# A change to a kernel

A Trainium2 kernel in raw Bass. Each change is traced through the code before it is run; then its result is given, and at the end why.

## The inputs

From the reference program:

~~~python
kernel_name = 'mk_macaron_d1_jaxref_r8_71a774'
~~~

The reference program's inputs, by name, type and shape:

~~~text
L0_attn_x: float32 [2, 2048, 256]
L0_attn_conv_w: float32 [3, 256, 192]
L0_attn_conv_b: float32 [192]
L0_attn_wq: float32 [64, 8, 64]
L0_attn_bq: float32 [8, 64]
L0_attn_wk: float32 [64, 8, 64]
L0_attn_bk: float32 [8, 64]
L0_attn_wv: float32 [64, 8, 64]
L0_attn_bv: float32 [8, 64]
L0_attn_wo: float32 [8, 64, 64]
L0_attn_bo: float32 [64]
L0_attn_proj_w: float32 [64, 256]
L0_attn_proj_b: float32 [256]
L0_ffn_gate_up_proj: float32 [8, 352, 256]
L0_ffn_down_proj: float32 [8, 256, 176]
L0_ffn_router_w: float32 [8, 256]
~~~

## The kernel

This version passes the check below. Parts that the changes do not touch are left out, as marked.

~~~python
from contextlib import ExitStack
import numpy as np
import concourse.bass as bass
from concourse import mybir
ALU = mybir.AluOpType
ACT = mybir.ActivationFunctionType
AX = mybir.AxisListType
F32 = mybir.dt.float32
F32R = mybir.dt.float32r
BF16 = mybir.dt.bfloat16
I32 = mybir.dt.int32
P = 128
BATCH, SEQ, D = 2, 2048, 256
TOKENS = BATCH * SEQ
TILES = TOKENS // P
DC = D // P
E, TOPK = 8, 2
H = 176
GU = 2 * H
HW = H // 2
HC = ((0, HW), (HW, HW))
EW = DC * GU + 2 * D
SLOT_TILES = (TOPK * TOKENS + E * (P - 1)) // P
SLOT_TILES += SLOT_TILES % 2
# ... lines 25 to 30 stand in the diff
GROUPS = TILES // GROUP
BATCHED = 4
EPS = 1e-5
# ... lines 34 to 53 stand in the diff
    with ctx:
        def sb(name, shape, dt=F32):
            return ctx.enter_context(nc.sbuf_tensor(name, shape, dt))
        def pb(name, banks):
            return ctx.enter_context(nc.psum_tensor(name, [P, 512 * banks], F32))
        def sem(name):
            return ctx.enter_context(nc.semaphore(name))
        x_sb = sb("x_sb", [P, TILES * D])
        h_ring = sb("h_ring", [P, GROUP, D])
# ... lines 63 to 75 stand in the diff
        ident_bf = sb("ident_bf", [P, P], BF16)
        before_bf = sb("before_bf", [P, P], BF16)
# ... lines 78 to 84 left out
        zeros = sb("zeros", [P, TILES * E])
        keep = sb("keep", [P, TILES])
        stats = sb("stats", [P, GROUP, 6])
        mv = sb("mv", [P, GROUP, 2])
# ... lines 89 to 106 stand in the diff
        eadj = sb("eadj", [P, E])
        slot = sb("slot", [P, TOPK, TILES])
# ... lines 109 to 152 stand in the diff
        F = pb("F", 1)
        SS = pb("SS", 2)
        G = pb("G", 1)
        loaded = sem("loaded")
        made = sem("made")
# ... lines 158 to 165 stand in the diff
        last = {n: sem(f"last_{n}") for n in "g0 g1 g2 g3 combined gate".split()}
        x_in = [sem(f"x_in{g}") for g in range(GROUPS)]
        R = [dict() for _ in range(2)]
        for L in range(2):
            for n in ("logits", "picked", "diff", "expd", "counted", "tiles", "lanes", "numbered", "tabled", "table", "gate_pool",
                      "staged", "g0", "g1", "g2", "g3", "rowsT", "rowsT_hi", "rowsT_lo", "gu", "silu",
                      "hid", "hidT", "hidT_hi", "hidT_lo",
# ... lines 173 to 186 stand in the diff
        out_rows = out.rearrange("b s d -> (b s) d").rearrange("(i p) d -> p i d", p=P)
        x_view = x_sb[:, :].rearrange("p (i d) -> p i d", d=D)
        w_view = w_lo[:, :].rearrange("p (e n) -> p e n", n=EW)
# ... lines 190 to 204 stand in the diff
            if not isinstance(n, int) or n > 0:
                eng.wait_ge(sem, n)
        FIRST_TURN, LOOP_FROM, LOOP_TO, LAST_TURN = -PRE - 1, 4, TILES - PRE - 1, TILES + POST
        def turns(eng, turn, chain=None, per=0):
            for i in range(FIRST_TURN, LOOP_FROM):
                turn(i, i % 2)
            with eng.Fori(0, (LOOP_TO - LOOP_FROM) // 2) as j:
                if chain:
                    chain.enter(j, per)
                for u in range(2):
                    turn(LOOP_FROM + 2 * j + u, u)
            if chain:
                chain.leave((LOOP_TO - LOOP_FROM) // 2)
            for i in range(LOOP_TO, LAST_TURN):
                turn(i, i % 2)
# ... lines 220 to 228 left out
        def is_tile(s):
# ... lines 230 to 235 stand in the diff
        @block.sync
        def _(sp):
# ... lines 238 to 258 left out
            def store_y(L):
# ... lines 260 to 262 left out
                with sp.Fori(0, SLOT_TILES // RING) as j:
                    for u in range(RING):
                        sp.wait_ge(r["y_sb"], RING * j + u + 1 + 2)
                        sp.dma_start(y_dram[bass.ds((RING * j + u) * P, P), :], y_sb[:, u, :]
                                     ).then_inc(r[f"st{u}"], 16)
                for u in range(RING):
# ... lines 269 to 274 stand in the diff
            store_second()
# ... lines 276 to 285 left out
        def _(pool):
            made_n = [0]
            def const_step(ins):
                ins.then_inc(made, 1)
                made_n[0] += 1
                pool.wait_ge(made, made_n[0])
# ... lines 292 to 305 left out
            const_step(pool.memset(keep[:, :], 1.0))
# ... lines 307 to 319 stand in the diff
                    for p in range(2):
                        pool.wait_ge(r["tiles"], 2 * j + p + 1)
                        for k in range(TOPK):
                            ins = pool.tensor_tensor(
# ... lines 324 to 351 left out
                        pool.sem_inc(z["gate"], 1)
# ... lines 353 to 357 left out
            def attention():
                t = T
                def turn(i, u):
# ... lines 361 to 366 left out
                    if there(b):
# ... lines 368 to 370 left out
                        pool.wait_ge(t["stage"], b + 1)
                        pool.sem_inc(t["gate"], 1)
                        for k in range(TOPK):
                            pool.indirect_dma_start(
# ... lines 375 to 381 stand in the diff
            end_phase(pool, 1)
# ... lines 383 to 392 left out
        def _(a):
            def experts(r):
                a.sem_inc(r["rowsT_hi"], 2)
                a.sem_inc(r["hidT_hi"], 2)
                a.sem_inc(r["y_sb"], 2)
# ... lines 398 to 426 left out
            def attention():
                t = T
                def turn(i, u):
# ... lines 430 to 452 stand in the diff
                        after(a, t["logits"], b)
                        a.activation(hT_sb[:, 0, :], A[:, D:2 * D], ACT.Copy).then_inc(t["hrT_sb"], 1)
                    if there(i + 1):
# ... lines 456 to 458 left out
                        for h in range(NH):
                            e = a.activation(pr[:, q, h, :], SS[:, h * P:(h + 1) * P], ACT.Exp,
# ... lines 461 to 467 stand in the diff
                a.preload_act_table(ACT.Copy)
                with a.Fori(0, TILES // 2) as j:
                    for p in range(2):
                        a.wait_ge(first["transposed"], 2 * j + p + 1)
# ... lines 472 to 474 left out
                a.activation(wtmp[:, 0, :], wtmp[:, 1, :], ACT.Exp).then_inc(r["expd"], 1)
# ... lines 476 to 482 stand in the diff
            experts(R[0])
# ... lines 484 to 491 left out
        def _(v):
            st = Steps(v, dve)
# ... lines 494 to 497 left out
            v.wait_ge(const, 3)
            v.tensor_scalar(erank[:, :], iota_f[:, 0:E], -float(E), None, ALU.add).then_inc(const, 1)
            v.tensor_scalar(number[:, :], iota_f[:, 0:TILES], float(P), part_f[:, 0:1], ALU.mult, ALU.add
# ... lines 501 to 519 stand in the diff
                    for u in range(GROUP):
                        st.did(v.bn_stats(stats[:, u, :], x_tile(GROUP * g + u)))
                    st.wait()
                    v.sem_inc(passed_dve, 1)
                    for u in range(GROUP):
                        st.did(v.bn_aggr(mv[:, u, :], stats[:, u, :]))
# ... lines 526 to 532 stand in the diff
                        if g:
                            v.wait_ge(first["transposed"], GROUP * (g - 1) + u + 1)
                        v.tensor_scalar(h_ring[:, u, :], x_tile(GROUP * g + u), mv[:, u, 0:1],
                                        rstd[:, u:u + 1], ALU.subtract, ALU.mult).then_inc(first["normed"], 1)
            def add_experts(z, t, q, rows_in):
                v.wait_ge(z[f"g{q}"], rows_in)
                for k in range(TOPK):
                    st.did(v.scalar_tensor_tensor(out=x_tile(t), in0=yg[:, q, k, :], scalar=wts[:, k, bass.ds(t, 1)],
                                                  in1=x_tile(t), op0=ALU.mult, op1=ALU.add))
                    st.wait()
                v.sem_inc(z["combined"], 1)
            def last_sum():
                v.sem_inc(last["combined"], PAIRS)
# ... lines 546 to 551 left out
            def route(L, from_psum):
# ... lines 553 to 603 left out
                with v.Fori(0, TILES // BATCHED // 2) as j:
                    for p in range(2):
                        v.wait_ge(r["tabled"], 2 * j + p + 1)
                        at = bass.ds((2 * j + p) * BATCHED, BATCHED)
                        for where, onehot, width, done in ((stile, tile_oh, SLOT_TILES, "tiles"),
                                                           (slane, lane_oh, P, "lanes")):
                            for k in range(TOPK):
                                ins = v.tensor_tensor(
# ... lines 612 to 628 left out
                v.sem_inc(r["hid"], 2)
                v.sem_inc(r["rowsT_lo"], 2)
                v.sem_inc(r["hidT_lo"], 2)
# ... lines 632 to 653 left out
            def attention():
                t = T
                def stats_of(b, col):
                    st.did(v.bn_stats(stats[:, col, :], x_tile(b)))
                    st.wait()
                    v.sem_inc(passed_dve, 1)
                    st.did(v.bn_aggr(mv4[:, col, :], stats[:, col, :]))
                def turn(i, u):
                    if there(i):
                        v.wait_ge(t["exp"], i + 1)
# ... lines 664 to 696 stand in the diff
                        st.did(v.tensor_reduce(nmax[:, q, :], SS[:, :].rearrange("p (h s) -> p h s", s=P), AX.X,
# ... lines 698 to 728 stand in the diff
                        v.tensor_copy(lg[:, bass.ds(b, 1), :].rearrange("p a e -> p (a e)"), G[:, P:P + E]
# ... lines 730 to 739 stand in the diff
            route(0, True)
# ... lines 741 to 751 left out
        def _(pe):
            held_regs = [pe.alloc_register(f"weights_held{u}") for u in range(2)]
            next_regs = [pe.alloc_register(f"weights_next{u}") for u in range(RING)]
            def weights_vo():
# ... lines 756 to 762 stand in the diff
                    pe.wait_ge(z["normed"], t + 1)
# ... lines 764 to 768 left out
                def logits(p, t):
# ... lines 770 to 801 left out
            def experts(r):
# ... lines 803 to 865 left out
                with pe.Fori(0, ROUNDS) as j:
                    at = [held(reg) for reg in held_regs + next_regs]
# ... lines 868 to 873 left out
                at = [held(reg) for reg in held_regs + next_regs]
                for u in range(2, 2 + RING):
                    s = RING * ROUNDS + u
# ... lines 877 to 914 stand in the diff
                            x = pe.transpose(CC[:, h * P:(h + 1) * P], pr[:, u, h, :], ident[:, :])
                        x.then_inc(t["prT"], 1)
# ... lines 917 to 923 stand in the diff
                        x.then_inc(t["xT"], 1)
                    if there(i - POST):
                        b, q = i - POST, (u + POST) % 2
# ... lines 927 to 969 stand in the diff
            pe.wait_ge(const, 5)
            first_router()
# ... lines 972 to 978 stand in the diff
            weights_vo()
            pe.wait_ge(const, 6)
# ... lines 981 to 986 left out
def kernel(**inputs):
# ... lines 988 to 990 left out
    from concourse.bass_utils import run_bass_kernel_spmd as _run
# ... lines 992 to 998 stand in the diff
        "wvT": _np.concatenate([a["L0_attn_wv"].transpose(2, 1, 0), a["L0_attn_bv"].T.reshape(KD, NH, 1)], 2),
# ... lines 1000 to 1021 left out
~~~

## The check

Each version is built for the chip and then run in the instruction-level simulator with its race detector on. The run must end, and the outputs must be finite and agree with the reference within bounds. A version can fail by a data race, a semaphore race, a deadlock, NaN or inf, wrong values, a read of memory that it has not written, or a refusal by the build. The simulator fills memory that was never written with NaN and refuses most reads of bytes that still belong to an earlier tile.

## Change 1, to the kernel above

~~~diff
--- before.py
+++ after.py
@@ -25,6 +25,9 @@
 TAPS, W = 3, 64
 NH, KD = 8, 64
 SCALE = float(KD) ** -0.5
+CW = TAPS * 3 * W + W
+V_AT = TAPS * 2 * W
+V_END = TAPS * 3 * W
 HEAD_AT = [4 * (h % 2) + h // 2 for h in range(NH)]
 PRE, POST = 5, 3
 GROUP = 8
@@ -34,20 +37,41 @@
 MAGIC = 12582912.0
 RSQRT_SEED = float(0x5F3759DF)
 MASKED = -1e9
+class Overlay:
+    def __init__(self, tensor):
+        self.tensor, self.at = tensor, 0
+    def take(self, rows, n, width):
+        first, self.at = self.at, self.at + n * width
+        return self.tensor[0:rows, first:self.at].rearrange("p (n w) -> p n w", w=width)
 class Steps:
-    def __init__(self, eng, sem):
-        self.eng, self.sem, self.n, self.loop = eng, sem, 0, 0
+    def __init__(self, eng, sem, gate=None):
+        self.eng, self.sem, self.gate, self.n, self.loop = eng, sem, gate, 0, 0
     def did(self, instruction):
         instruction.then_inc(self.sem, 1)
         self.n += 1
     def wait(self):
         self.eng.wait_ge(self.sem, self.loop + self.n)
+        if self.gate:
+            self.eng.sem_inc(self.gate, 1)
     def enter(self, var, per_round):
         self.n0, self.per_round = self.n, per_round
         self.loop = var * per_round
     def leave(self, rounds):
         assert self.n == self.n0 + self.per_round, (self.n - self.n0, self.per_round)
         self.n, self.loop = self.n0 + rounds * self.per_round, 0
+NEWTON = 1 + 3 * 4
+def newton(eng, st, va, g, t):
+    st.did(eng.tensor_scalar(g.bitcast(I32), va.bitcast(I32), -0.5, RSQRT_SEED, ALU.mult, ALU.add))
+    st.wait()
+    for _ in range(3):
+        st.did(eng.tensor_tensor(t, g, g, ALU.mult))
+        st.wait()
+        st.did(eng.tensor_tensor(t, t, va, ALU.mult))
+        st.wait()
+        st.did(eng.tensor_scalar(t, t, -0.5, 1.5, ALU.mult, ALU.add))
+        st.wait()
+        st.did(eng.tensor_tensor(g, g, t, ALU.mult))
+        st.wait()
 def macaron_kernel(nc, x, conv_w, conv_b, wq, wk, wvT, wo, bq, bk, bo, proj_w, proj_b, gupT, dpT, rwT,
                    out, h_dram, y_dram):
     ctx = ExitStack()
@@ -63,13 +87,15 @@
         w_lo = sb("w_lo", [P, E * EW])
         w_hi = sb("w_hi", [P, E * EW], F32R)
         rw_sb = sb("rw_sb", [P, DC * E])
-        conv_sb = sb("conv_sb", [P, TAPS * DC, 3 * W])
+        conv_lo = sb("conv_lo", [P, DC, CW], F32R)
+        conv_hi = sb("conv_hi", [P, DC, CW], F32R)
         convb_sb = sb("convb_sb", [P, 2])
-        wq_sb = sb("wq_sb", [W + 1, NH * KD])
-        wk_sb = sb("wk_sb", [W + 1, NH * KD])
+        wqk_lo = sb("wqk_lo", [W + 1, 2, NH * KD], F32R)
+        wqk_hi = sb("wqk_hi", [W + 1, 2, NH * KD], F32R)
         wvT_sb = sb("wvT_sb", [KD, NH, W + 1])
         wo_sb = sb("wo_sb", [KD, NH, W])
-        vo_sb = sb("vo_sb", [W + 1, NH * W])
+        wvo_hi = sb("wvo_hi", [W + 1, NH * W], F32R)
+        wvo_lo = sb("wvo_lo", [W + 1, NH * W], F32R)
         bo_sb = sb("bo_sb", [W, 1])
         proj_sb = sb("proj_sb", [W + 1, D])
         ident = sb("ident", [P, P])
@@ -89,18 +115,21 @@
         var = sb("var", [P, GROUP])
         rstd = sb("rstd", [P, GROUP])
         nt = sb("nt", [P, GROUP])
+        shared = sb("shared", [P, 2752])
+        shared_r = sb("shared_r", [P, 2048], F32R)
         hT_sb = sb("hT_sb", [P, 2, D])
         lg = sb("lg", [P, TILES, E])
-        lg2 = sb("lg2", [P, TILES, E])
-        tmp = sb("tmp", [P, TILES, E])
+        in_routing = Overlay(shared)
+        lg2 = in_routing.take(P, TILES, E)
+        tmp = in_routing.take(P, TILES, E)
         top = sb("top", [P, TOPK, TILES])
         pick = sb("pick", [P, TOPK, TILES])
         oh = sb("oh", [P, TOPK, TILES, E])
         sel_bf = sb("sel_bf", [P, TILES * E], BF16)
         wts = sb("wts", [P, TOPK, TILES])
         wtmp = sb("wtmp", [P, 2, TILES])
-        tot = sb("tot", [P, E, TILES])
-        cum = sb("cum", [P, E, TILES])
+        tot = in_routing.take(P, E, TILES)
+        cum = in_routing.take(P, E, TILES)
         ecnt = sb("ecnt", [P, E])
         etil = sb("etil", [P, E])
         etcum = sb("etcum", [P, E])
@@ -109,44 +138,54 @@
         stile = sb("stile", [P, TOPK, TILES])
         slane = sb("slane", [P, TOPK, TILES])
         slot_i = sb("slot_i", [P, TOPK, TILES], I32)
-        eidw = sb("eidw", [1, SLOT_TILES, E])
+        eidw = in_routing.take(1, SLOT_TILES, E)
         eidf = sb("eidf", [1, SLOT_TILES])
         at_i = sb("at_i", [1, SLOT_TILES + 2], I32)
         pr = sb("pr", [P, 2, NH, P])
         number = sb("number", [P, TILES])
         lane_oh = pr[:, :, :, :].rearrange("p b (k n) s -> p b k n s", k=TOPK)
-        tile_oh = h_ring[:, :, :].rearrange("p i d -> p (i d)")[:, 0:2 * TOPK * BATCHED * SLOT_TILES].rearrange(
-            "p (b k n s) -> p b k n s", b=2, k=TOPK, n=BATCHED)
+        tile_oh = in_routing.take(P, 2 * TOPK * BATCHED, SLOT_TILES).rearrange("p (b k n) s -> p b k n s", b=2, k=TOPK)
         tok_i = sb("tok_i", [P, SLOT_TILES], I32)
         RING = 4
         PAIRS = 4
         stage = sb("stage", [P, 2, RING], I32)
-        rows = sb("rows", [P, RING, D])
-        rowsT_hi = sb("rowsT_hi", [P, 2, D], F32R)
-        rowsT_lo = sb("rowsT_lo", [P, 2, D], F32R)
-        gate = sb("gate", [P, 2, H])
-        hid = sb("hid", [P, 2, H])
-        hidT_hi = sb("hidT_hi", [HW, 2, 2 * P], F32R)
-        hidT_lo = sb("hidT_lo", [HW, 2, 2 * P], F32R)
-        y_sb = sb("y_sb", [P, RING, D])
+        in_experts, in_experts_r = Overlay(shared), Overlay(shared_r)
+        rows = in_experts.take(P, RING, D)
+        rowsT_hi = in_experts_r.take(P, 2, D)
+        rowsT_lo = in_experts_r.take(P, 2, D)
+        gate = in_experts.take(P, 2, H)
+        hid = in_experts.take(P, 2, H)
+        hidT_hi = in_experts_r.take(HW, 2, 2 * P)
+        hidT_lo = in_experts_r.take(HW, 2, 2 * P)
+        y_sb = in_experts.take(P, RING, D)
         cstage = sb("cstage", [P, PAIRS, TOPK], I32)
         yg = sb("yg", [P, PAIRS, TOPK, D])
-        xT = sb("xT", [P, 2, DC, P + TAPS - 1])
-        qT = sb("qT", [W + 1, P])
-        kT = sb("kT", [W + 1, P])
-        vT = sb("vT", [W + 1, P])
-        qh = sb("qh", [P, 512])
-        kh = sb("kh", [P, 512])
-        vo = sb("vo", [P, 2, 512])
+        in_attention, in_attention_r = Overlay(shared), Overlay(shared_r)
+        qh_hi = in_attention_r.take(P, 1, 512)[:, 0, :]
+        qh_lo = in_attention_r.take(P, 1, 512)[:, 0, :]
+        kh_hi = in_attention_r.take(P, 1, 512)[:, 0, :]
+        kh_lo = in_attention_r.take(P, 1, 512)[:, 0, :]
+        vo = in_attention.take(P, 2, 512)
+        prT = in_attention.take(P, NH, P)
+        ha = in_attention.take(P, 2, D)
+        xT_hi = sb("xT_hi", [P, 2, DC, P + TAPS - 1], F32R)
+        xT_lo = sb("xT_lo", [P, 2, DC, P + TAPS - 1], F32R)
+        vtap = sb("vtap", [W, P])
+        qkv = sb("qkv", [W, 3, P])
+        qkv_hi = sb("qkv_hi", [W + 1, 3, P], F32R)
+        qkv_lo = sb("qkv_lo", [W + 1, 3, P], F32R)
         nmax = sb("nmax", [P, 2, NH])
         psums = sb("psums", [P, 2, NH])
         prec = sb("prec", [P, 2, NH])
-        prT = sb("prT", [P, NH, P])
-        mha = sb("mha", [P, W])
         mhaT = sb("mhaT", [W + 1, P])
-        ha = sb("ha", [P, 2, D])
         hr = sb("hr", [P, 2, D])
         mv4 = sb("mv4", [P, 4, 2])
+        var4 = sb("var4", [P, 4])
+        nt4 = sb("nt4", [P, 4])
+        rstd4 = sb("rstd4", [P, 4])
+        shift4 = sb("shift4", [P, 4])
+        conv_in = yg[:, :, :, :].rearrange("p n k d -> p (n k d)")[:, 0:DC * V_END].rearrange("p (c n) -> p c n", c=DC)
+        wqk_in = h_ring[0:W + 1, :, :].rearrange("p i d -> p (i d)")[:, 0:2 * NH * KD].rearrange("p (a n) -> p a n", a=2)
         A = pb("A", 1)
         B = pb("B", 1)
         CC = pb("CC", 2)
@@ -158,8 +197,9 @@
         const = sem("const")
         phase = sem("phase")
         dve = sem("dve")
-        act = sem("act")
+        pool_steps = sem("pool_steps")
         wprep = sem("wprep")
+        late = sem("late")
         high = sem("high")
         low = sem("low")
         first = {n: sem(f"first_{n}") for n in "normed transposed copied stored".split()}
@@ -173,14 +213,15 @@
                       "y", "y_sb", "st0", "st1", "st2", "st3"):
                 R[L][n] = sem(f"r{L}_{n}")
         T = {n: sem(f"a_{n}") for n in (
-            "g0", "g1", "gate", "stage", "combined", "normed", "xT", "hrT", "xT_sb", "hrT_sb", "halo", "qk", "v",
-            "qkv_sb", "qh", "kh", "vh", "qh_sb", "kh_sb", "vo_sb", "scores", "max", "exp", "rec", "norm", "prT",
-            "prT_a", "prT_d", "mha", "mha_sb", "mhaT", "mhaT_sb", "out", "logits", "res", "lg", "routed", "stored0", "stored1")}
+            "g0", "g1", "gate", "stage", "combined", "moments", "rstd", "normed", "xT", "hrT", "xT_hi", "xT_lo",
+            "hrT_sb", "halo", "conv", "qkv", "qkv_hi", "qkv_lo", "qh", "kh", "vh", "qh_hi", "kh_hi", "heads", "vo",
+            "scores", "max", "exp", "rec", "norm", "prT", "prT_even", "prT_odd", "mha", "mhaT", "out", "logits", "res",
+            "lg", "routed", "stored0", "stored1")}
         written = sem("written")
         rw_in = sem("rw_in")
         final = sem("final")
         passed_dve = sem("passed_dve")
-        passed_pe = sem("passed_pe")
+        passed_pool = sem("passed_pool")
         ENGINES = 5
         block = ctx.enter_context(nc.Block())
         x_rows = x.rearrange("b s d -> (b s) d").rearrange("(i p) d -> p i d", p=P)
@@ -190,15 +231,20 @@
         loads = [(w_view[:, :, 0:DC * GU], gupT)]
         loads += [(w_view[0:HW, :, DC * GU + c * D:DC * GU + (c + 1) * D], dpT[o:o + w, :, :])
                   for c, (o, w) in enumerate(HC)]
-        loads += [(conv_sb[:, :, :], conv_w), (convb_sb[:, 0:1], conv_b[0:2 * W, :]),
-                  (convb_sb[0:W, 1:2], conv_b[2 * W:3 * W, :]), (wq_sb[0:W, :], wq), (wq_sb[W:W + 1, :], bq),
-                  (wk_sb[0:W, :], wk), (wk_sb[W:W + 1, :], bk), (wvT_sb[:, :, :], wvT),
+        loads += [(conv_in, conv_w), (convb_sb[:, 0:1], conv_b[0:2 * W, :]),
+                  (convb_sb[W:2 * W, 1:2], conv_b[2 * W:3 * W, :]), (wvT_sb[:, :, :], wvT),
                   (wo_sb[:, :, :], wo), (bo_sb[:, :], bo), (proj_sb[0:W, :], proj_w), (proj_sb[W:W + 1, :], proj_b)]
-        N_CONST = 10 + BATCH + 4
+        late_loads = [(wqk_in[0:W, 0, :], wq), (wqk_in[W:W + 1, 0, :], bq), (wqk_in[0:W, 1, :], wk),
+                      (wqk_in[W:W + 1, 1, :], bk)]
+        N_CONST = 10 + BATCH + 4 + 1 + 2 * DC
         def weight_parts():
             for e in range(E):
                 for rows_of, cols in ((P, slice(e * EW, e * EW + DC * GU)), (HW, slice(e * EW + DC * GU, (e + 1) * EW))):
-                    yield w_lo[0:rows_of, cols], w_hi[0:rows_of, cols]
+                    yield w_lo[0:rows_of, cols], w_hi[0:rows_of, cols], w_lo[0:rows_of, cols].bitcast(F32R)
+            for c in range(DC):
+                yield conv_in[:, c, :], conv_hi[:, c, 0:V_END], conv_lo[:, c, 0:V_END]
+            for n in range(2):
+                yield wqk_in[:, n, :], wqk_hi[:, n, :], wqk_lo[:, n, :]
         def x_tile(t):
             return x_sb[:, bass.ds(t * D, D)]
         def after(eng, sem, n):
@@ -230,6 +276,8 @@
             return not isinstance(s, int) or 0 <= s < SLOT_TILES
         def there(b):
             return not isinstance(b, int) or 0 <= b < TILES
+        def upto(n):
+            return min(n, TILES) if isinstance(n, int) else n
         def end_phase(eng, k):
             eng.drain().then_inc(phase, 1)
             eng.wait_ge(phase, ENGINES * (k + 1))
@@ -269,6 +317,8 @@
                     sp.wait_ge(r[f"st{u}"], 16 * (SLOT_TILES // RING + 1))
             store_first()
             end_phase(sp, 0)
+            for dst, src in late_loads:
+                sp.dma_start(dst, src).then_inc(late, 16)
             end_phase(sp, 1)
             store_y(0)
             end_phase(sp, 2)
@@ -307,13 +357,19 @@
             for b in range(1, BATCH + 1):
                 edge = b * TILES // BATCH - 1
                 const_step(pool.memset(keep[:, edge:edge + 1], 0.0))
-            for t in (qT, kT, vT, mhaT):
-                const_step(pool.memset(t[W:W + 1, :], 1.0))
+            const_step(pool.memset(mhaT[W:W + 1, :], 1.0))
+            const_step(pool.memset(qkv[:, :, :], 1.0))
+            const_step(pool.tensor_copy(qkv_hi[W:W + 1, :, :], qkv[0:1, :, :]))
+            const_step(pool.memset(qkv[:, :, :], 0.0))
+            const_step(pool.tensor_copy(qkv_lo[W:W + 1, :, :], qkv[0:1, :, :]))
+            for c in range(DC):
+                for part in (conv_hi, conv_lo):
+                    const_step(pool.tensor_copy(part[:, c, V_END:], zeros[:, 0:W]))
             assert made_n[0] == N_CONST
             def low_parts():
-                for n, (whole, hi) in enumerate(weight_parts()):
+                for n, (whole, hi, lo) in enumerate(weight_parts()):
                     pool.wait_ge(high, n + 1)
-                    pool.tensor_tensor(whole.bitcast(F32R), whole, hi.bitcast(F32), ALU.subtract).then_inc(low, 1)
+                    pool.tensor_tensor(lo, whole, hi.bitcast(F32), ALU.subtract).then_inc(low, 1)
             def numbers(L):
                 r = R[L]
                 with pool.Fori(0, TILES // BATCHED // 2) as j:
@@ -375,7 +431,21 @@
                                 out=yg[:, q, k, :], out_offset=None, in_=y_dram[:, :],
                                 in_offset=bass.IndirectOffsetOnAxis(ap=cstage[:, q, k:k + 1], axis=0)
                             ).then_inc(t[f"g{q}"], 16)
-                turns(pool, turn)
+                    if u == 1:
+                        pool.wait_ge(t["moments"], i - FIRST_TURN + 1)
+                        after(pool, t["normed"], upto(i + 4))
+                        after(pool, t["routed"], upto(i - 2))
+                        pool.sem_inc(passed_pool, 1)
+                        steps.did(pool.tensor_scalar(var4[:, :], mv4[:, :, 1], EPS, None, ALU.add))
+                        steps.wait()
+                        newton(pool, steps, var4[:, :], rstd4[:, :], nt4[:, :])
+                        steps.did(pool.tensor_tensor(shift4[:, :], mv4[:, :, 0], rstd4[:, :], ALU.mult))
+                        steps.wait()
+                        steps.did(pool.tensor_scalar(shift4[:, :], shift4[:, :], -1.0, None, ALU.mult))
+                        steps.wait()
+                        pool.sem_inc(t["rstd"], 2)
+                steps = Steps(pool, pool_steps, passed_pool)
+                turns(pool, turn, steps, 3 + NEWTON)
             end_phase(pool, 0)
             low_parts()
             numbers(0)
@@ -430,23 +500,45 @@
                     if there(i + 1):
                         b, q = i + 1, (u + 1) % 2
                         a.wait_ge(t["qh"], b + 1)
-                        a.activation(qh[:, :], CC[:, 0:512], ACT.Copy, scale=SCALE).then_inc(t["qh_sb"], 1)
+                        a.activation(qh_hi, CC[:, 0:512], ACT.Copy, scale=SCALE).then_inc(t["qh_hi"], 1)
+                        a.wait_ge(t["kh"], b + 1)
+                        a.activation(kh_hi, CC[:, 512:1024], ACT.Copy).then_inc(t["kh_hi"], 1)
                         a.wait_ge(t["vh"], b + 1)
-                        a.activation(vo[:, q, :], F[:, :], ACT.Copy).then_inc(t["vo_sb"], 1)
+                        a.activation(vo[:, q, :], F[:, :], ACT.Copy).then_inc(t["vo"], 1)
+                    if u == 0 and (there(i + 4) or there(i - POST) or there(i - POST + 1)):
+                        a.wait_ge(t["rstd"], i - FIRST_TURN)
+                        for b, dst, done, col in ((i + 3, ha, t["normed"], 0), (i - POST, hr, t["routed"], 2)):
+                            for k in range(2):
+                                if not there(b + k):
+                                    continue
+                                if col == 0:
+                                    after(a, t["xT"], b + k - 1)
+                                    place = 1 - k
+                                else:
+                                    after(a, t["hrT"], b + k - 1)
+                                    after(a, t[f"stored{k}"], 8 * (b - 1 if k == 0 else b + 1))
+                                    place = k
+                                a.activation(dst[:, place, :], x_tile(b + k), ACT.Identity,
+                                             bias=shift4[:, col + k:col + k + 1],
+                                             scale=rstd4[:, col + k:col + k + 1]).then_inc(done, 1)
+                    if there(i + 2):
+                        a.wait_ge(t["qkv"], i + 3)
+                        a.activation(qkv_hi[0:W, :, :], qkv[:, :, :], ACT.Copy).then_inc(t["qkv_hi"], 1)
                     if there(i):
                         a.wait_ge(t["prT"], i + 1)
-                        a.activation(prT[:, 0:4, :], CC[:, 0:512].rearrange("p (h n) -> p h n", h=4),
-                                     ACT.Copy).then_inc(t["prT_a"], 1)
+                        for half, done in enumerate(("prT_even", "prT_odd")):
+                            a.activation(prT[:, 4 * half:4 * half + 4, :],
+                                         CC[:, 512 * half:512 * (half + 1)].rearrange("p (h n) -> p h n", h=4),
+                                         ACT.Copy).then_inc(t[done], 1)
                     if there(i + 3):
                         b, q = i + 3, (u + 3) % 2
                         a.wait_ge(t["xT"], b + 1)
                         if there(i - POST):
                             a.wait_ge(t["hrT"], i - POST + 1)
-                        after(a, t["qk"], b - 1)
-                        after(a, t["v"], b - 1)
+                        after(a, t["conv"], b - 1)
                         after(a, t["halo"], b - 1)
-                        a.activation(xT[:, q, :, TAPS - 1:], A[:, 0:D].rearrange("p (c n) -> p c n", c=DC),
-                                     ACT.Copy).then_inc(t["xT_sb"], 1)
+                        a.activation(xT_hi[:, q, :, TAPS - 1:], A[:, 0:D].rearrange("p (c n) -> p c n", c=DC),
+                                     ACT.Copy).then_inc(t["xT_hi"], 1)
                     if there(i - POST):
                         b = i - POST
                         a.wait_ge(t["hrT"], b + 1)
@@ -461,7 +553,7 @@
                                              bias=nmax[:, q, h:h + 1], accum_out=psums[:, q, h:h + 1])
                         e.then_inc(t["exp"], 1)
                 a.wait_ge(wprep, 1)
-                a.activation(vo_sb[:, :], A[0:W + 1, :], ACT.Copy).then_inc(wprep, 1)
+                a.activation(wvo_hi[:, :], A[0:W + 1, :], ACT.Copy).then_inc(wprep, 1)
                 a.preload_act_table(ACT.Exp)
                 turns(a, turn)
             def first_copies():
@@ -476,7 +568,9 @@
             a.sem_inc(first["copied"], 2)
             first_copies()
             end_phase(a, 0)
-            for whole, hi in weight_parts():
+            for n, (whole, hi, _) in enumerate(weight_parts()):
+                if n == 2 * E + DC:
+                    a.wait_ge(late, 16 * len(late_loads))
                 a.activation(hi, whole, ACT.Copy).then_inc(high, 1)
             difference(R[0])
             end_phase(a, 1)
@@ -501,19 +595,6 @@
                             ).then_inc(const, 1)
             v.wait_ge(const, 5)
             v.memset(at_i[:, :], 0)
-            def newton(cols):
-                va, g, t = var[:, 0:cols], rstd[:, 0:cols], nt[:, 0:cols]
-                st.did(v.tensor_scalar(t.bitcast(I32), va.bitcast(I32), 1, None, ALU.logical_shift_right))
-                st.wait()
-                st.did(v.tensor_scalar(g.bitcast(I32), t.bitcast(I32), -1.0, RSQRT_SEED, ALU.mult, ALU.add))
-                st.wait()
-                for _ in range(3):
-                    st.did(v.tensor_tensor(t, g, g, ALU.mult))
-                    st.wait()
-                    st.did(v.scalar_tensor_tensor(out=t, in0=t, scalar=-0.5, in1=va, op0=ALU.mult, op1=ALU.mult))
-                    st.wait()
-                    st.did(v.scalar_tensor_tensor(out=g, in0=t, scalar=1.5, in1=g, op0=ALU.add, op1=ALU.mult))
-                    st.wait()
             def first_norm():
                 for g in range(GROUPS):
                     v.wait_ge(x_in[g], 16)
@@ -526,7 +607,7 @@
                     st.wait()
                     st.did(v.tensor_scalar(var[:, :], mv[:, :, 1], EPS, None, ALU.add))
                     st.wait()
-                    newton(GROUP)
+                    newton(v, st, var[:, :], rstd[:, :], nt[:, :])
                     if g:
                         v.wait_ge(first["stored"], 16 * g)
                     for u in range(GROUP):
@@ -664,33 +745,37 @@
                         v.reciprocal(prec[:, u, :], psums[:, u, :]).then_inc(t["rec"], 1)
                     if there(i + 2):
                         b, q = i + 2, u
-                        v.wait_ge(t["xT_sb"], b + 1)
-                        after(v, t["qk"], b)
-                        after(v, t["v"], b)
-                        v.tensor_scalar(xT[:, 1 - q, :, 0:TAPS - 1], xT[:, q, :, P:P + TAPS - 1],
-                                        keep[:, bass.ds(b, 1)], None, ALU.mult).then_inc(t["halo"], 1)
+                        v.wait_ge(t["xT_lo"], b + 1)
+                        after(v, t["conv"], b)
+                        for part in (xT_hi, xT_lo):
+                            halo = v.tensor_scalar(part[:, 1 - q, :, 0:TAPS - 1], part[:, q, :, P:P + TAPS - 1].bitcast(F32),
+                                                   keep[:, bass.ds(b, 1)], None, ALU.mult)
+                        halo.then_inc(t["halo"], 1)
                     if there(i + 1):
-                        v.wait_ge(t["kh"], i + 2)
-                        v.tensor_copy(kh[:, :], CC[:, 512:1024]).then_inc(t["kh_sb"], 1)
-                    if u == 0 and (there(i + 4) or there(i - POST) or there(i - POST + 1)):
+                        v.wait_ge(t["qh_hi"], i + 2)
+                        v.scalar_tensor_tensor(out=qh_lo, in0=CC[:, 0:512], scalar=SCALE, in1=qh_hi.bitcast(F32),
+                                               op0=ALU.mult, op1=ALU.subtract)
+                        v.wait_ge(t["kh_hi"], i + 2)
+                        v.tensor_tensor(kh_lo, CC[:, 512:1024], kh_hi.bitcast(F32), ALU.subtract
+                                        ).then_inc(t["heads"], 1)
+                    if there(i + PRE):
+                        b, q = i + PRE, (u + PRE) % 2
+                        add_experts(t, b, q, 8 * TOPK * (b - q + 2))
+                        if u == 0:
+                            after(v, t["rstd"], i - FIRST_TURN)
+                            v.sem_inc(passed_dve, 1)
+                        stats_of(b, u)
+                    if there(i + 2):
+                        v.wait_ge(t["conv"], i + 3)
+                        after(v, t["qkv_hi"], i + 2)
+                        v.tensor_scalar(qkv[:, 0, :], B[0:W, 0:P], convb_sb[0:W, 0:1], None, ALU.add)
+                        v.tensor_scalar(qkv[:, 1, :], B[W:2 * W, 0:P], convb_sb[W:2 * W, 0:1], None, ALU.add)
+                        st.did(v.tensor_scalar(vtap[:, :], B[W:2 * W, P + 1:2 * P + 1], convb_sb[W:2 * W, 1:2], None,
+                                               ALU.add))
                         st.wait()
-                        st.did(v.tensor_scalar(var[:, 0:4], mv4[:, :, 1], EPS, None, ALU.add))
+                        st.did(v.tensor_tensor(qkv[:, 2, :], B[0:W, P:2 * P], vtap[:, :], ALU.add))
                         st.wait()
-                        newton(4)
-                        for b, dst, done, col in ((i + 3, ha, t["normed"], 0), (i - POST, hr, t["routed"], 2)):
-                            for k in range(2):
-                                if not there(b + k):
-                                    continue
-                                if col == 0:
-                                    after(v, t["xT"], b + k - 1)
-                                    place = 1 - k
-                                else:
-                                    after(v, t["hrT"], b + k - 1)
-                                    after(v, t[f"stored{k}"], 8 * (b - 1 if k == 0 else b + 1))
-                                    place = k
-                                v.tensor_scalar(dst[:, place, :], x_tile(b + k), mv4[:, col + k, 0:1],
-                                                rstd[:, col + k:col + k + 1], ALU.subtract, ALU.mult
-                                                ).then_inc(done, 1)
+                        v.sem_inc(t["qkv"], 1)
                     if there(i + 1):
                         q = (u + 1) % 2
                         v.wait_ge(t["scores"], i + 2)
@@ -698,31 +783,31 @@
                                                ALU.max))
                         st.wait()
                         v.tensor_scalar(nmax[:, q, :], nmax[:, q, :], -1.0, None, ALU.mult).then_inc(t["max"], 1)
-                    if there(i):
-                        v.wait_ge(t["prT"], i + 1)
-                        v.tensor_copy(prT[:, 4:8, :], CC[:, 512:1024].rearrange("p (h n) -> p h n", h=4)
-                                      ).then_inc(t["prT_d"], 1)
-                    if there(i - 1):
-                        v.wait_ge(t["mhaT"], i)
-                        v.tensor_scalar(mhaT[0:W, :], G[0:W, 0:P], bo_sb[:, 0:1], None, ALU.add
-                                        ).then_inc(t["mhaT_sb"], 1)
-                    if there(i + PRE):
-                        b, q = i + PRE, (u + PRE) % 2
-                        add_experts(t, b, q, 8 * TOPK * (b - q + 2))
-                        stats_of(b, u)
                     if there(i + 2):
-                        v.wait_ge(t["v"], i + 3)
-                        v.tensor_scalar(qT[0:W, :], B[0:W, 0:P], convb_sb[0:W, 0:1], None, ALU.add)
-                        v.tensor_scalar(kT[0:W, :], B[W:2 * W, 0:P], convb_sb[W:2 * W, 0:1], None, ALU.add)
-                        v.tensor_scalar(vT[0:W, :], B[0:W, P:2 * P], convb_sb[0:W, 1:2], None, ALU.add
-                                        ).then_inc(t["qkv_sb"], 1)
+                        v.wait_ge(t["qkv_hi"], i + 3)
+                        v.tensor_tensor(qkv_lo[0:W, :, :], qkv[:, :, :], qkv_hi[0:W, :, :].bitcast(F32), ALU.subtract
+                                        ).then_inc(t["qkv_lo"], 1)
+                    if there(i + 3):
+                        b, q = i + 3, (u + 3) % 2
+                        v.wait_ge(t["xT_hi"], b + 1)
+                        after(v, t["hrT_sb"], i - POST + 1)
+                        v.tensor_tensor(xT_lo[:, q, :, TAPS - 1:], A[:, 0:D].rearrange("p (c n) -> p c n", c=DC),
+                                        xT_hi[:, q, :, TAPS - 1:].bitcast(F32), ALU.subtract).then_inc(t["xT_lo"], 1)
                     if there(i - 1):
                         b = i - 1
                         v.wait_ge(t["out"], b + 1)
+                        if there(i - POST):
+                            v.wait_ge(t["logits"], i - POST + 1)
                         st.did(v.tensor_tensor(x_tile(b), x_tile(b), G[:, D:2 * D], ALU.add))
                         st.wait()
                         v.sem_inc(t["res"], 1)
+                        if u == 0:
+                            after(v, t["rstd"], i - FIRST_TURN)
+                            v.sem_inc(passed_dve, 1)
                         stats_of(b, 2 + u)
+                    if u == 1:
+                        st.wait()
+                        v.sem_inc(t["moments"], 2)
                     if there(i - POST):
                         b = i - POST
                         v.wait_ge(t["logits"], b + 1)
@@ -730,10 +815,17 @@
                                       ).then_inc(t["lg"], 1)
                     if there(i):
                         v.wait_ge(t["mha"], i + 1)
-                        v.tensor_copy(mha[:, :], F[:, 0:W]).then_inc(t["mha_sb"], 1)
+                        v.tensor_scalar(mhaT[0:W, :], F[0:W, 0:P], bo_sb[:, 0:1], None, ALU.add
+                                        ).then_inc(t["mhaT"], 1)
+                v.wait_ge(wprep, 2)
+                v.tensor_tensor(wvo_lo[:, :], A[0:W + 1, :], wvo_hi[:, :].bitcast(F32), ALU.subtract).then_inc(wprep, 1)
                 st.did(v.memset(mv4[:, :, :], 1.0))
-                v.memset(xT[:, 0, :, 0:TAPS - 1], 0.0).then_inc(const, 1)
-                turns(v, turn, st, 12 + 2 * (1 + TOPK + 2 + 3))
+                for part in (xT_hi, xT_lo):
+                    lead = v.tensor_scalar(part[:, 0, :, 0:TAPS - 1],
+                                           zeros[:, 0:DC * (TAPS - 1)].rearrange("p (c n) -> p c n", c=DC),
+                                           1.0, None, ALU.mult)
+                lead.then_inc(const, 1)
+                turns(v, turn, st, 2 * (TOPK + 2 + 2 + 1 + 3))
             first_norm()
             end_phase(v, 0)
             v.wait_ge(loaded, 16 * len(loads))
@@ -756,7 +848,7 @@
                 for h in range(NH):
                     i = pe.matmul(A[0:W + 1, h * W:(h + 1) * W], wvT_sb[:, h, :], wo_sb[:, h, :], start=True, stop=True)
                 i.then_inc(wprep, 1)
-                pe.wait_ge(wprep, 2)
+                pe.wait_ge(wprep, 3)
             def first_router():
                 z = first
                 def turn(u, t):
@@ -877,38 +969,59 @@
                     step(s, s, 0, at[u], at[u - 2])
             def attention():
                 t = T
+                def split(dst, stationary, moving, start, stop, **kw):
+                    for n, (s, m) in enumerate(((0, 0), (0, 1), (1, 0))):
+                        x = pe.matmul(dst, stationary[s], moving[m], start=start and n == 0, stop=stop and n == 2, **kw)
+                    return x
                 def turn(i, u):
                     if there(i + 1):
                         b, q = i + 1, (u + 1) % 2
-                        pe.wait_ge(t["qkv_sb"], b + 1)
-                        after(pe, t["prT_a"], i)
-                        after(pe, t["prT_d"], i)
-                        for o, wgt, src, done in ((0, wq_sb, qT, "qh"), (512, wk_sb, kT, "kh")):
+                        pe.wait_ge(t["qkv_lo"], b + 1)
+                        after(pe, t["prT_odd"], i)
+                        for n, done in enumerate(("qh", "kh")):
                             for m in range(4):
-                                x = pe.matmul(CC[:, o + m * P:o + (m + 1) * P], wgt[:, m * P:(m + 1) * P], src[:, :],
-                                              start=True, stop=True)
+                                cols = slice(m * P, (m + 1) * P)
+                                x = split(CC[:, 512 * n + m * P:512 * n + (m + 1) * P],
+                                          (wqk_hi[:, n, cols], wqk_lo[:, n, cols]),
+                                          (qkv_hi[:, n, :], qkv_lo[:, n, :]), True, True)
                             x.then_inc(t[done], 1)
-                        after(pe, t["mha_sb"], i)
-                        after(pe, t["vo_sb"], b)
-                        pe.matmul(F[:, :], vT[:, :], vo_sb[:, :], start=True, stop=True).then_inc(t["vh"], 1)
-                        pe.wait_ge(t["qh_sb"], b + 1)
-                        pe.wait_ge(t["kh_sb"], b + 1)
+                        after(pe, t["mhaT"], i)
+                        after(pe, t["vo"], b)
+                        split(F[:, :], (qkv_hi[:, 2, :], qkv_lo[:, 2, :]), (wvo_hi[:, :], wvo_lo[:, :]), True, True
+                              ).then_inc(t["vh"], 1)
+                    if there(i + 2):
+                        b, q = i + 2, u
+                        pe.wait_ge(t["xT_lo"], b + 1)
+                        after(pe, t["halo"], b)
+                        after(pe, t["qkv"], b)
+                        for c in range(DC):
+                            for k in range(TAPS):
+                                split(B[:, 0:P], (conv_hi[:, c, k * P:(k + 1) * P],
+                                                  conv_lo[:, c, k * P:(k + 1) * P]),
+                                      (xT_hi[:, q, c, k:k + P], xT_lo[:, q, c, k:k + P]),
+                                      c == 0 and k == 0, c == DC - 1 and k == TAPS - 1)
+                        for c in range(DC):
+                            split(B[:, P:2 * P + TAPS - 1], (conv_hi[:, c, V_AT:V_AT + P],
+                                                             conv_lo[:, c, V_AT:V_AT + P]),
+                                  (xT_hi[:, q, c, :], xT_lo[:, q, c, :]), c == 0, False, skip_group_check=True)
+                        for c in range(DC):
+                            x = split(B[:, P:2 * P], (conv_hi[:, c, V_AT + P:], conv_lo[:, c, V_AT + P:]),
+                                      (xT_hi[:, q, c, TAPS - 1:], xT_lo[:, q, c, TAPS - 1:]), False, c == DC - 1,
+                                      skip_group_check=True)
+                        x.then_inc(t["conv"], 1)
+                    if there(i + 1):
+                        b = i + 1
+                        pe.wait_ge(t["heads"], b + 1)
                         after(pe, t["exp"], b)
                         for m in range(2):
                             pe.matmul(SS[:, 512 * m:512 * (m + 1)], ident_bf[:, :], mask_bf[:, :], start=True,
                                       stop=False, skip_group_check=True)
                         for h in range(NH):
                             lo, at, m = KD * (h % 2), HEAD_AT[h], h // 2
-                            x = pe.matmul(SS[:, at * P:(at + 1) * P], qh[lo:lo + KD, m * P:(m + 1) * P],
-                                          kh[lo:lo + KD, m * P:(m + 1) * P], start=False, stop=(m == 3),
-                                          skip_group_check=True)
+                            part = (slice(lo, lo + KD), slice(m * P, (m + 1) * P))
+                            x = split(SS[:, at * P:(at + 1) * P], (qh_hi[part], qh_lo[part]), (kh_hi[part], kh_lo[part]),
+                                      False, m == 3, skip_group_check=True)
                         x.then_inc(t["scores"], 1)
-                    if there(i - 1):
-                        pe.wait_ge(t["mha_sb"], i)
-                        after(pe, t["res"], i - 1)
-                        after(pe, t["lg"], i - POST)
-                        pe.sem_inc(passed_pe, 1)
-                        pe.transpose(G[0:W, 0:P], mha[:, :], ident[:, :]).then_inc(t["mhaT"], 1)
                     if there(i):
                         pe.wait_ge(t["norm"], i + 1)
                         for h in range(NH):
@@ -917,7 +1030,7 @@
                     if there(i + 3):
                         b, q = i + 3, (u + 1) % 2
                         pe.wait_ge(t["normed"], b + 1)
-                        after(pe, t["xT_sb"], b)
+                        after(pe, t["xT_lo"], b)
                         after(pe, t["hrT_sb"], i - POST)
                         for c in range(DC):
                             x = pe.transpose(A[:, c * P:(c + 1) * P], ha[:, q, c * P:(c + 1) * P], ident[:, :])
@@ -927,43 +1040,29 @@
                         pe.wait_ge(t["routed"], b + 1)
                         after(pe, t["hrT_sb"], b)
                         if not there(i + 3):
-                            pe.wait_ge(t["xT_sb"], TILES)
+                            pe.wait_ge(t["xT_lo"], TILES)
                         for c in range(DC):
                             x = pe.transpose(A[:, D + c * P:D + (c + 1) * P], hr[:, u, c * P:(c + 1) * P],
                                              ident[:, :])
                         x.then_inc(t["hrT"], 1)
-                    if there(i + 2):
-                        b, q = i + 2, u
-                        pe.wait_ge(t["xT_sb"], b + 1)
-                        after(pe, t["halo"], b)
-                        after(pe, t["qkv_sb"], b)
-                        for o, w, dst, done in ((0, 2 * W, B[:, 0:P], "qk"), (2 * W, W, B[0:W, P:2 * P], "v")):
-                            for c in range(DC):
-                                for k in range(TAPS):
-                                    x = pe.matmul(dst, conv_sb[:, k * DC + c, o:o + w], xT[:, q, c, k:k + P],
-                                                  start=(c == 0 and k == 0), stop=(c == DC - 1 and k == TAPS - 1))
-                            x.then_inc(t[done], 1)
+                    after(pe, t["res"], upto(i - 1))
+                    after(pe, t["lg"], i - POST)
                     if there(i - 1):
-                        pe.wait_ge(t["mhaT_sb"], i)
+                        pe.wait_ge(t["mhaT"], i)
+                        pe.matmul(G[:, D:2 * D], mhaT[:, :], proj_sb[:, :], start=True, stop=True
+                                  ).then_inc(t["out"], 1)
                     if there(i - POST):
-                        if not there(i - 1):
-                            pe.wait_ge(t["res"], TILES)
                         pe.wait_ge(t["hrT_sb"], i - POST + 1)
-                        after(pe, t["lg"], i - POST)
                         for c in range(DC):
                             x = pe.matmul(G[:, P:P + E], hT_sb[:, 0, c * P:(c + 1) * P], rw_sb[:, c * E:(c + 1) * E],
                                           start=(c == 0), stop=(c == DC - 1))
                         x.then_inc(t["logits"], 1)
-                    if there(i - 1):
-                        pe.matmul(G[:, D:2 * D], mhaT[:, :], proj_sb[:, :], start=True, stop=True
-                                  ).then_inc(t["out"], 1)
                     if there(i):
-                        pe.wait_ge(t["prT_a"], i + 1)
-                        pe.wait_ge(t["prT_d"], i + 1)
-                        pe.wait_ge(t["vo_sb"], i + 2 if there(i + 1) else i + 1)
-                        for h in range(NH):
-                            x = pe.matmul(F[:, 0:W], prT[:, HEAD_AT[h], :], vo[:, u, h * W:(h + 1) * W],
-                                          start=(h == 0), stop=(h == NH - 1))
+                        pe.wait_ge(t["vo"], i + 2 if there(i + 1) else i + 1)
+                        for n, h in enumerate(list(range(0, NH, 2)) + list(range(1, NH, 2))):
+                            pe.wait_ge(t["prT_even" if n < 4 else "prT_odd"], i + 1)
+                            x = pe.matmul(F[0:W, 0:P], vo[:, u, h * W:(h + 1) * W], prT[:, HEAD_AT[h], :],
+                                          start=(n == 0), stop=(n == NH - 1))
                         x.then_inc(t["mha"], 1)
                 turns(pe, turn)
             pe.wait_ge(rw_in, 16)
@@ -972,7 +1071,7 @@
             pe.wait_ge(loaded, 16 * len(loads))
             end_phase(pe, 0)
             route(0)
-            pe.wait_ge(low, 2 * E)
+            pe.wait_ge(low, 2 * E + DC + 2)
             end_phase(pe, 1)
             experts(R[0])
             end_phase(pe, 2)
@@ -992,7 +1091,8 @@
     a = {n: _np.asarray(v) for n, v in inputs.items()}
     f32 = {
         "x": a["L0_attn_x"],
-        "conv_w": a["L0_attn_conv_w"].reshape(TAPS, DC, P, 3 * W).transpose(2, 0, 1, 3).reshape(P, TAPS * DC, 3 * W),
+        "conv_w": _np.concatenate([part.reshape(TAPS, DC, P, -1).transpose(2, 1, 0, 3).reshape(P, DC, -1) for part in
+                                   (a["L0_attn_conv_w"][:, :, 0:2 * W], a["L0_attn_conv_w"][:, :, 2 * W:])], 2),
         "conv_b": a["L0_attn_conv_b"].reshape(3 * W, 1),
         "wq": a["L0_attn_wq"].reshape(W, NH * KD),
         "wk": a["L0_attn_wk"].reshape(W, NH * KD),
~~~

### Trace

1. Diff order.
 - Constants: `CW`=640, `V_AT`=384, `V_END`=576, class `Overlay`, gated `Steps`, a module-level `newton` with `NEWTON`=13.
 - Tensors: conv, q/k and vo weights become F32R hi/lo pairs. `shared` [P,2752] and `shared_r` [P,2048] overlay the routing, expert and attention buffers. `conv_in` lies on `yg`, `wqk_in` on `h_ring`.
 - Semaphores: `act` becomes `pool_steps`; `late`, `moments`, `rstd`, `heads` and hi/lo names arrive.
 - Loads and pool: `late_loads`, `weight_parts` with three outputs, new `N_CONST`, pool rstd work.
 - ACT: affine norms, `qkv_hi`, `kh_hi`, both prT halves. DVE: lo parts, conv bias, new order. PE: `split`, new conv, transposed mha. Host: conv_w layout.

2. Overlay sizes. SLOT_TILES = 9208//128 = 71, made even, 72. Routing: 4·256 + 576 + 16·72 = 1024+576+1152 = 2752. Experts: 1024+352+352+1024 = 2752; F32R 4·512 = 2048. Attention: 1024+1024+512 = 2560; F32R 4·512 = 2048. All fit. SBUF columns added are about 12.8K against 13.6K removed, so space shrinks.

3. Does an overlay get reused too early? Routing to experts crosses `end_phase(...,1)`, experts to attention `end_phase(...,2)`. For attention to the second routing, even without counting a barrier, DVE leaves attention only after `v.wait_ge(t["mha"], i + 1)` with i=31, so PE has finished with `vo` and `prT`; `ha` was transposed turns earlier. Safe for DVE writes of `lg2`, `tmp` and `tile_oh`.

4. Staging. `conv_in` uses 1152 of yg's 2048 columns; gathers into yg come in attention, after `low_parts` on the same pool. `wqk_in` lands in h_ring after `end_phase(sp, 0)`. ACT waits `late` 64 at n=18 = 2E+DC, the first wqk part; pool follows `high`; PE waits `low` 20 = 16+2+2. PE waits `loaded` before phase 0 ends, which covers conv_in. The wait that ends `store_first` is left out.

5. Pool constants: mhaT, two memsets, two copies, four zero copies = 9 against the former 4; `N_CONST` grows by 1+2·2 = 5. Agrees. The copies write `qkv_hi[W:W+1]` from `qkv[0:1]`, partition 0 to 64; the Trainium skill does not say this is illegal for GpSimd. Each step waits for the previous, so the second memset does not overtake the copy.

6. Conv algebra. Host columns: 3·128 q/k, then 3·64 v, 576 = `V_END`; columns 576..639 are zero. Columns 384:512 hold v taps 0 and 1, moving all 130 columns into B[:,128:258]. Tap 1 is on rows 64..127, read at `P + 1:2 * P + 1`, so x[s+1]. Columns 512:640 hold tap 2 and zeros, moving `TAPS - 1:`. The sum is right. On PSUM flags, the Trainium skill's PSUM page says a starting matmul clears the bank's bits but not its data. B[:,0:P] is complete before the second start, and the tap-2 group has start False, so it adds.

7. Step counts. DVE per turn: add_experts 2, stats 2, vtap and sum 2, max 1, residual and stats 3, total 10; `2 * (TOPK + 2 + 2 + 1 + 3)` = 20. Pool per pair: 1+13+2 = 16 = `3 + NEWTON`. The `leave` asserts hold.

8. rstd handshake. Turns start at -6. DVE adds 2 to `moments` at -5, -3, ... Pool at i=-5 waits 2, at -3 waits 4 and normed 1. ACT at -4 waits rstd 2 and normalises tile 0 only, so normed 1 is met. At i=29 pool waits min(33,32)=32; ACT at 28 did tile 31. At i=33 routed 31; ACT at 32 did tiles 29 and 30. ACT at 34 waits rstd 40; pool has 20 odd turns, 40. In the loop i is at most 25, so i+4=29 needs no clamp. DVE rewrites mv4 at even i after rstd i+6. `moments` follows `st.wait()`, covering all bn_aggr. Columns: DVE at turns i, i+1 fills tiles i+5, i+6 in columns 0, 1; ACT at i+2 uses exactly those.

9. Is there a cycle within a turn? At a middle turn 10: PE qh/kh/vh needs qkv_lo 12, mhaT 10, vo 11, all of turn 9. PE conv needs xT_lo 13, halo 12, qkv 12, turn 9. DVE then makes heads from qh_hi and kh_hi, qkv from conv 13. ACT makes qkv_hi 13 after its affine, which needs xT 13 and rstd 16 of turn 9. PE scores waits heads 12, then DVE max, qkv_lo. ACT prT needs PE transposes behind `norm`, whose maker is left out, driven by `rec` at DVE's turn start. ACT xT_hi, hrT_sb, then DVE xT_lo waiting hrT_sb 8. PE out needs res 9, lg 7, mhaT 10, earlier. DVE residual waits out 10 and logits 8; mha follows prT_odd. The pool's block on moments at an odd turn comes after its gather for that turn. No cycle.

10. Bank sharing. A: PE writes xT then hrT; ACT reads after hrT; DVE after hrT_sb; PE again after xT_lo and hrT_sb. G: DVE reads after logits; PE writes after res and lg. B: reused after qkv. F: mha waits vo 12; the next vh waits mhaT. CC: ACT reads bank 2 while DVE reads bank 1; PE transposes after heads. At i=31 the first PE block is skipped, but the mha block of turn 30 waited prT_odd 31. Closed.

11. SBUF reuse. qkv is rewritten after qkv_hi i+2; qkv_hi of tile i+2 is written after `vh`, so PE has finished tile i+1. qkv_lo follows through qkv_hi. qh_lo and kh_lo follow qh/kh of the turn, which PE issues after the previous scores. xT slots: xT_hi waits conv and halo b-1, the tile two back. Halo lead for slot 0 is zeroed before `const` 6. mhaT is rewritten after out.

12. Operands. Each DVE instruction has one PSUM tensor at most, and the bias scalar moved to partitions W:2W matches its input. `wprep` goes 1, 2, 3 in order across PE, ACT, DVE. mha as vo stationary and prT moving yields [W, q], and bo is added per partition. The merged seed -0.5·bits + constant works in fp32 with conversion, leaving three Newton steps.

13. No fault met. The riskiest new access is ACT's read of `rstd4`/`shift4` while pool recomputes them; `after(pool, t["normed"], upto(i + 4))` with the routed wait closes it. Residual doubt sits on the pool copy across partitions and hidden lines. Forecast: pass.

Verdict before the run: it passes the check (chance of passing: 77 in 100).

### Result

The version passed the check.

## Why change 1 passed

A near version failed with a data race:

~~~text
PsumBankConflict: PSUM bank conflict (core 0): DVE READ(A) and the earlier Activation READ(A) both use PSUM bank 0, partitions 0-31, and nothing orders them: the earlier instruction is Activation instruction #419 and engine DVE is only synchronized with Activation instructions through #418.
Prior Instruction I-1585 : ACT Activation wait:S[a_hrT]>=1 out=[dt.float32@hT_sb_set:[[512, 128], [1, 256]]] in=[dt.float32@A_set+256:[[512, 128], [1, 256]], 0, 1, 0] func=ActivationFunctionType.Copy  update:S[a_hrT_sb]++1
[cut]
~~~

From that version to this one (the hunks that bear on the fault; 7 others are left out):

~~~diff
--- before.py
+++ after.py
@@ -787,4 +791,5 @@
                         b, q = i + 3, (u + 3) % 2
                         v.wait_ge(t["xT_hi"], b + 1)
+                        after(v, t["hrT_sb"], i - POST + 1)
                         v.tensor_tensor(xT_lo[:, q, :, TAPS - 1:], A[:, 0:D].rearrange("p (c n) -> p c n", c=DC),
                                         xT_hi[:, q, :, TAPS - 1:].bitcast(F32), ALU.subtract).then_inc(t["xT_lo"], 1)
~~~

The near version broke at PSUM tensor `A`, where one bank holds xT in `A[:, 0:D]` and hrT in `A[:, D:2 * D]`. In one turn ACT copies the first half into `xT_hi`, then copies the second into `hT_sb`, signalling `hrT_sb`. The change makes DVE a second reader of the first half, for `xT_lo`.

`v.wait_ge(t["xT_hi"], b + 1)` orders DVE only behind the first ACT copy, so the second could still be reading the bank. `after(v, t["hrT_sb"], i - POST + 1)` closes that. At turn 10 DVE waits for xT_hi 14 and hrT_sb 8, the latter being that turn's ACT copy of tile 7. For turns below 3 the wait is skipped, and no hrT copy exists then.

The near version lacks that line. Its message names the pair's ACT side: the copy that waits `S[a_hrT]>=1`, reads `A_set+256` and updates `S[a_hrT_sb]`. DVE is ordered only through #418, likely the `xT_hi` copy; the DVE instruction is cut from the message, but in the turns printed above the only DVE read of `A` is the `xT_lo` subtract.

The deciding rule is in the message: two engines' reads of one bank and quadrant must be ordered. The Trainium skill's PSUM page agrees, reporting ScalarE and VectorE reads colliding on trn2, even at disjoint columns. The near version on a chip: not run.

The trace in hindsight. The forecast was right. Step 10 decided it with "ACT reads after hrT; DVE after hrT_sb; PE again after xT_lo and hrT_sb", whose "DVE after hrT_sb" is the order the near version lacks. Step 13 put the most risk on `rstd4` and `shift4`; that access is ordered as stated, but the near failure lay in bank `A`. The pass settles, for the simulator, the doubt about the pool copies from partition 0 to 64. Step 4 noted that the end of `store_first` is left out, and step 9 leaned on the unprinted maker of `norm`.

To carry over. When a change gives a second engine a read of a PSUM bank, check that it is ordered against every other engine's access to that bank and quadrant, reads of other columns included, not only after the copy that it follows.
